# A change to a kernel

A Trainium2 kernel in raw Bass. Each change is traced through the code before it is run; then its result is given, and at the end why.

## The inputs

From the reference program:

~~~python
kernel_name = 'mk_flamingo_gated_d2_seqx_r4_20b055'
~~~

The reference program's inputs, by name, type and shape:

~~~text
x: float32 [8, 256, 512]
ctx_2048: float32 [8, 256, 512]
mask_SxS2_bc0: bool [256, 256]
mask_BxS2_bk0: bool [8, 256]
g_xattn: float32 [2]
g_ffn: float32 [2]
L0_xattn_Wq: float32 [512, 512]
L0_xattn_bq: float32 [512]
L0_xattn_Wk: float32 [128, 512]
L0_xattn_bk: float32 [128]
L0_xattn_Wv: float32 [128, 512]
L0_xattn_bv: float32 [128]
L0_xattn_Wo: float32 [512, 512]
L0_xattn_bo: float32 [512]
L0_ffn_w_fc: float32 [2048, 512]
L0_ffn_w_proj: float32 [512, 2048]
L1_xattn_Wq: float32 [512, 512]
L1_xattn_Wg: float32 [512, 512]
L1_xattn_bg: float32 [512]
L1_xattn_Wkv: float32 [1024, 512]
L1_xattn_Wo: float32 [512, 512]
L1_ffn_w12: float32 [8, 512, 512]
L1_ffn_w3: float32 [8, 512, 256]
L1_ffn_router_w: float32 [8, 512]
L1_ffn_expert_bias: float32 [8]
L1_ffn_sw1: float32 [2048, 512]
L1_ffn_sw2: float32 [2048, 512]
L1_ffn_sw3: float32 [512, 2048]
~~~

## The kernel

This version passes the check below. Parts that the changes do not touch are left out, as marked.

~~~python
from contextlib import ExitStack
import concourse.bass as bass
from concourse import mybir
F32 = mybir.dt.float32
F16 = mybir.dt.float16
U8 = mybir.dt.uint8
I32 = mybir.dt.int32
ALU = mybir.AluOpType
ACT = mybir.ActivationFunctionType
AX_X = mybir.AxisListType.X
P = 128
B, S, D = 8, 256, 512
# ... lines 13 to 15 left out
H0, G0, HD0 = 32, 8, 16
STK = 64
H1, HD1 = 16, 32
F0 = 2048
FS, E, FR = 2048, 8, 256
TOP = 2
NT = (B * S * TOP - E) // P + E
CH = 256
# ... lines 24 to 34 left out
def flamingo(nc, a, out, phases="ABCD"):
    with ExitStack() as ctx:
        used = {}
        def sb(name, shape, dt=F32, stack=None):
            used[name] = used.get(name, 0) + 1
            name = name if used[name] == 1 else f"{name}_{used[name]}"
            return (stack or ctx).enter_context(nc.sbuf_tensor(name, shape, dt))
# ... lines 42 to 59 left out
        bank = [ctx.enter_context(nc.psum_tensor(f"bank{i}", [P, 512], F32)) for i in range(8)]
        def bank16(i):
            return bank[i][:, :].bitcast(F16)
        X = sb("X", [P, TILES, D])
        ident = sb("ident", [P, P])
        ident16 = sb("ident16", [P, P], F16)
# ... lines 66 to 105 left out
        l_ch, l_var, l_rstd, l_nm, l_half = (sem("l_" + n) for n in ("chain", "var", "rstd", "nmean", "half"))
# ... lines 107 to 142 left out
        def ln_mean(dve, kind, b):
            l = nth[(kind, b)]
            dve.wait_ge(l_rstd, l + 1)
            nc.vector.scalar_tensor_tensor(out=n_mean[:, l % 2, :], in0=n_mv[:, l % 2, :, 0], scalar=-1.0,
                                           in1=n_rstd[:, l % 2, :], op0=ALU.mult, op1=ALU.mult).then_inc(l_nm, 1)
# ... lines 148 to 155 left out
        def split(pool, kind, b, t=0):
# ... lines 157 to 161 left out
            nc.gpsimd.tensor_tensor(fcut[:, j % RJ, 1, :], fx[:, j % RJ, :], fcut[:, j % RJ, 0, :],
                                    ALU.subtract).then_inc(j_lo, 1)
# ... lines 164 to 228 left out
def phase_a(nc, a, env):
    sem, bank, bank16, X, ident, ident16, tg = (env[k] for k in (
        "sem", "bank", "bank16", "X", "ident", "ident16", "tg"))
# ... lines 232 to 235 left out
    def sb(name, shape, dt=F32):
        return env["sb"](name, shape, dt, stack=st)
    KV = G0 * HD0
# ... lines 239 to 249 left out
    NST = 3
# ... lines 251 to 271 left out
    madd = sb("a_madd", [P, 2, S], F16)
    maddT = sb("a_maddT", [P, 2, S], F16)
    pad = sb("a_pad", [P, 2, B, 2])
    qs = sb("a_qs", [P, 2, H0, STK], F16)
    qT = sb("a_qT", [P, 2, H0 // 2, S], F16)
    ks = sb("a_ks", [P, 2, G0, 3, STK], F16)
# ... lines 278 to 287 stand in the diff
    pl = sb("a_pl", [P, NP, D], F16)
    rec = sb("a_rec", [P, 2, 2, 8])
    on = sb("a_on", [P, 2, 2, D])
# ... lines 291 to 297 stand in the diff
    k_bin, k_bhi, k_blo, k_bias = (sem("k_" + n) for n in ("bias_in", "bias_hi", "bias_lo", "bias"))
    x_in = [sem(f"n_x{i}") for i in range(3)]
    c_in = [sem(f"n_c{i}") for i in range(2)]
    w_in, o_in, g_tr, g_hi, g_lo = (sem("g_" + n) for n in ("in", "wo_in", "tr", "hi", "lo"))
    o_hi, o_lo, o_tp = (sem("o_" + n) for n in ("hi", "lo", "turned"))
    n_ch, n_var, n_rstd, n_nm, n_nrm, n_half = (sem("n_" + n) for n in (
        "chain", "var", "rstd", "nmean", "normed", "half"))
# ... lines 305 to 307 left out
    s_in = [sem(f"t_in{i}") for i in range(NST)]
    t_use, t_mag, t_part, t_tot, t_red, t_ch = (sem("t_" + n) for n in (
        "use", "mag", "part", "tot", "red", "chain"))
    t_tp = [sem(f"t_turned{i}") for i in range(2)]
# ... lines 312 to 330 stand in the diff
    def cut_piece(b, n):
        if 4 <= b < 7 and n in CUT_AT:
# ... lines 333 to 352 stand in the diff
        r, c = (i - 16) // 4, (i - 16) % 4
        return a["L0_ffn_w_proj"][r * P:(r + 1) * P, c * D:(c + 1) * D]
# ... lines 355 to 359 left out
    with nc.Block() as block:
        @block.sync
        def _(sp):
            def load_ctx(f):
                if f == 1:
                    sp.wait_ge(c_lo, 2)
                if f >= 2:
                    sp.wait_ge(x_lo, 2 * (f - 1))
                for t in range(2):
                    sp.dma_start(fbuf[:, t, :], ctx_tiles[:, 2 * f + t, :]).then_inc(c_in[t], 16)
            def place_ctx(f):
# ... lines 371 to 381 left out
            def place_x(f):
                if f >= 2:
                    sp.wait_ge(ev["Q1"], f - 1)
                for t in range(2):
                    sp.wait_ge(x_lo, 2 * (f - 1) + t + 1)
                    cols = slice(t * P, (t + 1) * P)
                    sp.dma_start_transpose(XTh[:, :, f % 2, cols], fcut[:, t, 0, :]).then_inc(x_tp[f % 2], 16)
                    sp.dma_start_transpose(XTl[:, :, f % 2, cols], fcut[:, t, 1, :]).then_inc(x_tp[f % 2], 16)
            def load_piece(l):
# ... lines 391 to 402 stand in the diff
            sp.dma_start(X[:, 0:2, :], x_tiles[:, 0:2, :]).then_inc(x_in[0], 16)
            load_ctx(0)
# ... lines 405 to 415 left out
            place_ctx(0)
            load_ctx(1)
            sp.dma_start(raw4[:, :, :], a["L0_xattn_Wo"].rearrange("(r p) c -> p r c", p=P)).then_inc(o_in, 16)
# ... lines 419 to 455 stand in the diff
        @block.tensor
        def _(pe):
            pe.sem_inc(ev["AV"], 4)
            def wait(n, b, count=1, per=1):
                pe.wait_ge(ev[n], b * per + count)
            def project(dst, xh, xl, w_h, w_l, b, tt, n, what):
# ... lines 462 to 467 left out
                nc.tensor.matmul(dst, ones2[:, :], bias[:, bias_of[what]], start=False, stop=True).then_inc(ev[n], 1)
            def q_of(b, tt):
                if tt:
# ... lines 471 to 508 stand in the diff
                for r in range(2):
                    last = nc.tensor.matmul(bk[:, r * S:(r + 1) * S], qT[:, par, 2 * g + r, tt * P:(tt + 1) * P],
# ... lines 511 to 532 stand in the diff
                wait("L", b, n + 3, NS)
                into = bank[BAV + g // 2 % 2]
                for r in range(2):
                    for qt in range(2):
# ... lines 537 to 547 stand in the diff
                wait("ON", b, G0 // 2 + 2, G0 // 2)
                for tt in range(2):
                    for k in range(KC):
                        last = nc.tensor.transpose(bank[BM + tt][:, k * P:(k + 1) * P], on[:, b % 2, tt, k * P:(k + 1) * P],
# ... lines 552 to 586 left out
            for k in range(2):
                for t in range(2):
                    last = nc.tensor.transpose(bank16(1)[:, k * S + t * P:k * S + (t + 1) * P],
                                               madd[:, t, k * P:(k + 1) * P], ident16[:, :])
            last.then_inc(k_tr, 1)
# ... lines 592 to 646 stand in the diff
        @block.scalar
        def _(act):
            act.sem_inc(ev["E"], 2)
            def wait(n, b, count=1, per=1):
                act.wait_ge(ev[n], b * per + count)
# ... lines 652 to 680 stand in the diff
                    nc.scalar.activation(oTh[:, tt], bank[BM + tt][:, :].rearrange("p (k c) -> p k c", k=KC), ACT.Copy)\
                      .then_inc(ev[f"hO{tt}"], 1)
            def normal(f, t):
                act.wait_ge(n_nm, f + 1)
                if f:
                    act.wait_ge(c_lo, 2 * f + 2)
                dst = fbuf[:, t, :] if f else stage[:, t, :]
                nc.scalar.activation(dst, X[:, 2 * f + t, :], ACT.Identity, bias=nmean[:, t:t + 1],
                                     scale=rstd[:, t:t + 1]).then_inc(n_nrm, 1)
            def absolute(i):
                act.wait_ge(s_in[i % NST], 16 * (i // NST) + 16)
# ... lines 692 to 695 left out
            def sign(i):
# ... lines 697 to 699 left out
                else:
                    act.wait_ge(t_use, NPIECE - 1 + i)
# ... lines 702 to 704 left out
            nc.scalar.activation(bias[0:1, :], brow[:, :], ACT.Copy).then_inc(k_bhi, 1)
            normal(0, 0)
            normal(0, 1)
            for g in range(8):
                act.wait_ge(g_tr, g + 1)
                if g < 2:
                    dst, src = XTh[:, :, 0, g * P:(g + 1) * P], bank[g][:, :].rearrange("p (k c) -> p k c", k=KC)
                elif g < 6:
                    dst, src = wqh[:, g - 2, :], bank[g][:, :]
                else:
                    dst, src = wkvh[:, 2 * (g - 6):2 * (g - 6) + 2, :], bank[g][:, :].rearrange("p (k c) -> p k c", k=2)
# ... lines 716 to 732 stand in the diff
                    if summed(b, n) is not None:
# ... lines 734 to 750 stand in the diff
        def _(pool):
            pool.sem_inc(ev["L"], 2)
# ... lines 753 to 756 left out
            def deviation(f):
                pool.wait_ge(n_var, f + 1)
                nc.gpsimd.tensor_tensor(rstd[:, :], ve[:, :], mhalf[:, :], ALU.pow).then_inc(n_rstd, 1)
            def ctx_high(f, t):
# ... lines 761 to 767 left out
            def ctx_low(f, t):
                pool.wait_ge(c_hi, 2 * f + t + 1)
                nc.gpsimd.tensor_tensor(fcut[:, t, 1, :], fbuf[:, t, :], fcut[:, t, 0, :],
                                        ALU.subtract).then_inc(c_lo, 1)
            def x_high(f, t):
                pool.wait_ge(n_nrm, 2 * f + t + 1)
                pool.wait_ge(c_tp[f % 2], ct_count(f))
                pool.wait_ge(c_wr, 64 * (f + 1))
                nc.gpsimd.tensor_copy(fcut[:, t, 0, :], fbuf[:, t, :]).then_inc(x_hi, 1)
            def x_low(f, t):
                pool.wait_ge(x_hi, 2 * (f - 1) + t + 1)
                nc.gpsimd.tensor_tensor(fcut[:, t, 1, :], fbuf[:, t, :], fcut[:, t, 0, :],
                                        ALU.subtract).then_inc(x_lo, 1)
            deviation(0)
            for t in range(2):
                ctx_high(0, t)
                ctx_low(0, t)
            deviation(1)
            for t in range(2):
                ctx_high(1, t)
                ctx_low(1, t)
# ... lines 789 to 812 stand in the diff
            for n, credit in (("ON", 2), ("M", 2)):
                dve.sem_inc(ev[n], credit)
            def wait(n, b, count=1, per=1):
                dve.wait_ge(ev[n], b * per + count)
            PER = G0 // 2
            nlink = Chain(dve, n_ch)
            tlink = Chain(dve, t_ch)
            def moments(f):
# ... lines 821 to 832 left out
            def mean(f):
                dve.wait_ge(n_rstd, f + 1)
                nc.vector.scalar_tensor_tensor(out=nmean[:, :], in0=mv[:, :, 0], scalar=-1.0, in1=rstd[:, :],
                                               op0=ALU.mult, op1=ALU.mult).then_inc(n_nm, 1)
            def magnitude(i):
                l = NPIECE + i
                dve.wait_ge(s_in[l % NST], 16 * (l // NST) + 16)
                m = i // 16
                nc.vector.tensor_scalar(stage[:, l % NST, :], stage[:, l % NST, :], scale[:, 2 + m:3 + m], ROUND,
                                        ALU.mult, ALU.add).then_inc(t_mag, 1)
            def scales():
# ... lines 844 to 847 left out
                nc.vector.tensor_tensor(scale[:, 6:7], scale[:, 1:2], tg[:, 2:3], ALU.mult).then_inc(t_red, 1)
            def low_q(b, tt):
                wait(f"hq{tt}", b)
                nc.vector.scalar_tensor_tensor(out=qs[:, tt, :, 2 * HD0:3 * HD0],
# ... lines 852 to 886 stand in the diff
                o = bank[BAV + p % 2][:, 0:16 * (HD0 + 1)].rearrange("p (t h c) -> p t h c", t=2, h=8)
                link(nc.vector.reciprocal(rec[:, p % 2], o[:, :, :, HD0]))
                if b >= 2 and p == 0:
                    wait("To1", b - 2)
                nc.vector.tensor_tensor(on[:, b % 2, :, p * P:(p + 1) * P].rearrange("p t (h c) -> p t h c", h=8),
                                        o[:, :, :, 0:HD0],
                                        rec[:, p % 2].unsqueeze(3).broadcast_to([P, 2, 8, HD0]), ALU.mult)\
                  .then_inc(ev["ON"], 1)
            def low_output(b):
                for tt in range(2):
                    wait(f"hO{tt}", b)
                    nc.vector.tensor_tensor(oTl[:, tt], bank[BM + tt][:, :].rearrange("p (k c) -> p k c", k=KC),
                                            oTh[:, tt], ALU.subtract).then_inc(ev[f"lO{tt}"], 1)
            def residual(b):
                for tt in range(2):
                    wait(f"O{tt}", b)
                    nc.vector.scalar_tensor_tensor(out=X[:, 2 * b + tt, :], in0=bank[BM + tt][:, :], scalar=tg[:, 0:1],
                                                   in1=X[:, 2 * b + tt, :], op0=ALU.mult, op1=ALU.add)\
                      .then_inc(ev[f"x{tt}"], 1)
# ... lines 906 to 912 stand in the diff
            nc.vector.memset(vv[:, :, :, :, HD0:HD0 + 1], 1.0)
            moments(0)
            mean(0)
            nc.vector.memset(ones2[:, :], 1.0)
            dve.wait_ge(k_bhi, 1)
            nc.vector.tensor_tensor(blow[:, :], brow[:, :], bias[0:1, :], ALU.subtract).then_inc(k_blo, 1)
            for g in range(8):
                dve.wait_ge(g_hi, g + 1)
                if g < 2:
                    cols = slice(g * P, (g + 1) * P)
                    dst, hi, src = XTl[:, :, 0, cols], XTh[:, :, 0, cols], bank[g][:, :].rearrange("p (k c) -> p k c", k=KC)
                elif g < 6:
                    dst, hi, src = wql[:, g - 2, :], wqh[:, g - 2, :], bank[g][:, :]
                else:
                    k = slice(2 * (g - 6), 2 * (g - 6) + 2)
                    dst, hi, src = wkvl[:, k, :], wkvh[:, k, :], bank[g][:, :].rearrange("p (k c) -> p k c", k=2)
                nc.vector.tensor_tensor(dst, src, hi, ALU.subtract).then_inc(g_lo, 1)
            dve.wait_ge(k_in, 32)
            nc.vector.tensor_scalar(padf[:, :], pad8[:, :], MASKED, None, ALU.mult).then_inc(k_pad, 1)
            nc.vector.tensor_scalar(madd[:, :, :], m8[:, :, :], MASKED, None, ALU.mult).then_inc(k_m, 1)
            dve.wait_ge(k_tr, 1)
            nc.vector.tensor_scalar(pad[:, :, :, 0], bank[0][:, 0:2 * B].rearrange("p (t b) -> p t b", t=2), -1.0, None,
                                    ALU.mult)
# ... lines 936 to 989 stand in the diff
def phase_b(nc, a, env):
    sem, bank, X, ident, tg = (env[k] for k in ("sem", "bank", "X", "ident", "tg"))
# ... lines 992 to 994 left out
    def sb(name, shape, dt=F32):
        return env["sb"](name, shape, dt, stack=st)
# ... lines 997 to 1035 left out
    with nc.Block() as block:
# ... lines 1037 to 1126 left out
        def _(act):
# ... lines 1128 to 1144 left out
            def high(n):
# ... lines 1146 to 1148 left out
                for g in range(NH):
                    cols = slice(g * D, (g + 1) * D)
                    nc.scalar.activation(hcut[:, n % 2, 0, cols], h32[:, n % 2, cols], ACT.Copy).then_inc(b_hi, 1)
            def high_weight(g):
                w, k = group(g)
                act.wait_ge(w_tr, g + 1)
                nc.scalar.activation(cwh[:, w, k, :], bank[6 + g % 2][:, :], ACT.Copy).then_inc(w_hi, 1)
# ... lines 1156 to 1248 left out
        def _(dve):
# ... lines 1250 to 1278 left out
            def moments(n):
                nc.vector.memset(hold[:, :], 0.0)
                link(nc.vector.bn_aggr(mv[:, n % 2, :], stats[:, n % 2, :, :].rearrange("p h s -> p (h s)")))
                nc.vector.tensor_scalar(ve[:, n % 2:n % 2 + 1], mv[:, n % 2, 1:2], 1e-6, None, ALU.add).then_inc(b_var, 1)
            def mean(n):
                dve.wait_ge(b_rs, n + 1)
                nc.vector.scalar_tensor_tensor(out=rs[:, n % 2, 1:2], in0=mv[:, n % 2, 0:1], scalar=-1.0,
                                               in1=rs[:, n % 2, 0:1], op0=ALU.mult, op1=ALU.mult).then_inc(b_nm, 1)
# ... lines 1287 to 1351 left out
def phase_c(nc, a, env):
    sem, bank, X, ident, tg = (env[k] for k in ("sem", "bank", "X", "ident", "tg"))
# ... lines 1354 to 1357 left out
    def sb(name, shape, dt=F32):
        return env["sb"](name, shape, dt, stack=st)
    WQ, WG, WK, WV, WO = range(5)
    GPH = P // HD1
    VW, AW = P + 1, P + GPH
# ... lines 1363 to 1367 left out
    vv = sb("c_v", [P, 2, KC, VW])
# ... lines 1369 to 1382 left out
    ev = {n: sem("c_" + n) for n in names}
    def ctx_rows(n):
        return slice(n * P, (n + 1) * P)
    def load_ctx(sp, b):
        for t in range(2):
            cols = slice(t * P, (t + 1) * P)
            sp.dma_start_transpose(CTh[:, :, b % 2, cols], ctx_hi[ctx_rows(2 * b + t), :]).then_inc(c_ct[b % 2], 16)
            sp.dma_start_transpose(CTl[:, :, b % 2, cols], ctx_lo[ctx_rows(2 * b + t), :]).then_inc(c_ct[b % 2], 16)
    with nc.Block() as block:
        @block.sync
        def _(sp):
# ... lines 1394 to 1402 left out
            def place_x(b):
                if b >= 2:
                    sp.wait_ge(ev["G1"], b - 1)
                for t in range(2):
                    cols = slice(t * P, (t + 1) * P)
                    env["place"](sp, "x", b, t, XTh[:, :, b % 2, cols], XTl[:, :, b % 2, cols])
# ... lines 1409 to 1461 left out
        def _(pe):
            pe.wait_ge(c_one, 1)
            def wait(n, b):
                pe.wait_ge(ev[n], b + 1)
# ... lines 1466 to 1481 left out
            for b in range(B):
# ... lines 1483 to 1495 left out
                for c in range(KC):
                    dst = bank[0][:, c * VW:(c + 1) * VW] if c < 3 else bank[1][:, 0:VW]
# ... lines 1498 to 1517 left out
                for tt in range(2):
                    wait(f"lG{tt}", b)
                    for c in range(KC):
                        qT = qq[:, c // 2, (c % 2) * 2 * P + tt * P:(c % 2) * 2 * P + (tt + 1) * P]
                        dst = bank[2 + tt][:, c * AW:(c + 1) * AW] if c < 3 else bank[6 + tt][:, 0:AW]
# ... lines 1523 to 1526 left out
        def _(act):
# ... lines 1528 to 1531 left out
            def high_output(b):
                for tt in range(2):
                    act.wait_ge(ev[f"OG{tt}"], b + 1)
                    if b:
                        act.wait_ge(ev[f"tO{tt}"], 32 * b)
                    nc.scalar.activation(ogc[:, tt, 0, :], og[:, tt, :], ACT.Copy).then_inc(ev["hO"], 1)
# ... lines 1538 to 1558 left out
            def wait(n, b):
                dve.wait_ge(ev[n], b + 1)
# ... lines 1561 to 1632 left out
def phase_d(nc, a, env):
    sem, bank, X, ident, tg, three = (env[k] for k in ("sem", "bank", "X", "ident", "tg", "three"))
    XTh, XTl, whs, wls, whd, wld, rows = (env[k] for k in ("XTh", "XTl", "whs", "wls", "whd", "wld", "rows"))
    st = ExitStack()
    def sb(name, shape, dt=F32, stack=None):
        return env["sb"](name, shape, dt, stack=stack or st)
    HC = FR // P
    JC = CH // P
    NS = FS // CH
# ... lines 1642 to 1644 left out
    LAST = NS - 1
# ... lines 1646 to 1683 left out
    before = sb("r_before", [P, TILES, E], F32, rst)
# ... lines 1685 to 1779 left out
        for tt in range(TPB):
# ... lines 1781 to 1802 left out
        for tt in range(TPB):
# ... lines 1804 to 2221 left out
~~~

## The check

Each version is built for the chip and then run in the instruction-level simulator with its race detector on. The run must end, and the outputs must be finite and agree with the reference within bounds. A version can fail by a data race, a semaphore race, a deadlock, NaN or inf, wrong values, a read of memory that it has not written, or a refusal by the build. The simulator fills memory that was never written with NaN and refuses most reads of bytes that still belong to an earlier tile.

## Change 1, to the kernel above

~~~diff
--- before.py
+++ after.py
@@ -278,10 +278,10 @@
     kn, kp = ks[:, :, :, 0, :], ks[:, :, :, 1, :]
     kT = sb("a_kT", [P, 2, 2 * G0, S], F16)
     VW = 2 * HD0 + 1
-    vv = sb("a_v", [P, 2, 2, G0, VW], F16)
-    mx = sb("a_mx", [P, 2, 2, H0 // 2])
-    nmx = sb("a_nmx", [P, 2, H0], F16)
-    nT = sb("a_nT", [H0, 2, P], F16)
+    vv = sb("a_v", [P, 3, 2, G0, VW], F16)
+    mx = sb("a_mx", [P, 2, 2, 2, H0 // 4])
+    nmx = sb("a_nmx", [P, 2, 2, H0 // 2], F16)
+    nT = sb("a_nT", [H0 // 2, 2, 2 * P], F16)
     NP = 4
     prob = sb("a_prob", [P, 2, D])
     ph = sb("a_ph", [P, NP, D], F16)
@@ -291,7 +291,7 @@
     oTh = sb("a_oTh", [P, 2, KC, P], F16)
     oTl = sb("a_oTl", [P, 2, KC, P], F16)
     names = ("Q0", "Q1", "KV0", "KV1", "hq0", "hq1", "lq0", "lq1", "hk0", "hk1",
-             "lk0", "lk1", "hv0", "hv1", "lv0", "lv1", "tq", "tk", "cq", "ck", "S", "M", "nm0", "nm1",
+             "lk0", "lk1", "hv0", "hv1", "lv0", "lv1", "tq", "tk", "cq", "ck", "S", "M", "nm",
              "nt", "nc", "ng", "ST", "E", "L", "AV", "ON", "To0", "To1", "hO0", "hO1", "lO0", "lO1", "O0", "O1", "x0", "x1", "ch")
     ev = {n: sem("a_" + n) for n in names}
     k_in, k_ch, k_pad, k_tr, k_m = (sem("k_" + n) for n in ("in", "chain", "pad", "tr", "mask"))
@@ -312,19 +312,19 @@
     NS = 2 * G0 * 2
     LAG = 3
     BST, BAV, BS, BM = 0, 2, 4, 6
-    PQ, PK = (0, 3), (1, 4)
-    TQ, TK = (6, 8), (7, 9)
-    FIRST, LAST = 10, 29
+    PQ, PK = (10, 14), (12, 16)
+    TURN0, TURN1 = 19, 0
+    NEG0, NEG1 = 18, 4
+    OTURN, OUT = 5, (7, 8)
     NORM = LAG + 8
-    OTURN, OUT = 11, (13, 14)
     NPIECE = 32
     ROUND = 12582912.0
-    SUM_AT = [15, 17, 19, 21, 23, 25, 27, 29]
-    CUT_AT = [15, 18, 20, 22, 26, 29]
+    SUM_AT = [1, 5, 9, 13, 17, 21, 25, 29]
+    CUT_AT = [1, 6, 11, 17, 23, 28]
     LAST_AT = [1, 3, 5, 7, 9, 11, 13, 15, 17, 19, 21, 23, 25, 27]
     def which(m):
         u = m % 16
-        return m // 16, 2 * (u // 4) + u % 2, u // 2 % 2
+        return u // 8, 4 * (m // 16) + 2 * (u // 4 % 2) + u % 2, u // 2 % 2
     def summed(b, n):
         if b < 4 and n in SUM_AT:
             return 8 * b + SUM_AT.index(n)
@@ -333,20 +333,13 @@
             return 6 * (b - 4) + CUT_AT.index(n)
         if b == 7 and n in LAST_AT:
             return 18 + LAST_AT.index(n)
-    def due(n):
-        if not FIRST <= n < LAST:
-            return range(0)
-        return range((n - FIRST) * NS // (LAST - FIRST), (n + 1 - FIRST) * NS // (LAST - FIRST))
-    NEGS = tuple(next(n for n in range(NS) if due(n).stop >= m) + 2 for m in (NS // 2, NS))
-    assert NEGS[1] < NS
-    NEGU = [max(u for u, n in enumerate(at) if n <= NEGS[0]) for at in (CUT_AT, SUM_AT)]
     def xt_count(f):
         return 64 * (f // 2 + f % 2)
     def ct_count(f):
         return 64 * (f // 2 + 1)
     def bodies(body):
         for b in range(B):
-            body(b, b % 2, b < B - 1)
+            body(b, b % 2, b < B - 1, b < B - 2)
     def wpiece(i):
         if i < 16:
             return a["L0_ffn_w_fc"][i * P:(i + 1) * P, :]
@@ -391,12 +384,12 @@
                 if l >= NST:
                     sp.wait_ge(t_use, l - NST + 1)
                 sp.dma_start(stage[:, l % NST, :], wpiece(l % NPIECE)).then_inc(s_in[l % NST], 16)
-            def place_maxima(b, tt):
-                sp.wait_ge(ev["nc"], 2 * b + tt + 1)
+            def place_maxima(b, h):
+                sp.wait_ge(ev["nc"], 2 * b + h + 1)
                 for half in range(2):
                     r = 4 * HD0 * half + NEG
-                    sp.dma_start(qT[r:r + 1, b % 2, :, tt * P:(tt + 1) * P],
-                                 nT[half * (H0 // 2):(half + 1) * (H0 // 2), tt, :]).then_inc(ev["ng"], 16)
+                    sp.dma_start(qT[r:r + 1, b % 2, 8 * h:8 * h + 8, :], nT[8 * half:8 * half + 8, h, :])\
+                      .then_inc(ev["ng"], 16)
             def place_piece(i):
                 sp.wait_ge(t_use, NPIECE + i + 1)
                 sp.dma_start_transpose(whome(i), tern[:, i % 2, :]).then_inc(t_tp[i % 2], 16)
@@ -419,37 +412,40 @@
             place_ctx(1)
             sp.dma_start(X[:, 4:16, :], x_tiles[:, 4:16, :]).then_inc(x_in[2], 16)
             place_x(1)
+            load_ctx(2)
             for r in range(KC):
                 sp.wait_ge(o_lo, r + 1)
                 sp.dma_start_transpose(woh[:, :, r * P:(r + 1) * P], cut4[:, r, 0, :]).then_inc(o_tp, 16)
                 sp.dma_start_transpose(wol[:, :, r * P:(r + 1) * P], cut4[:, r, 1, :]).then_inc(o_tp, 16)
+            place_ctx(2)
             sp.wait_ge(g_tr, 2)
             for l in range(NST):
                 load_piece(l)
             sp.wait_ge(o_tp, 16 * 2 * KC)
             place_maxima(0, 0)
+            place_x(2)
             place_maxima(0, 1)
             for b in range(B):
-                f = b + 2
+                f = b + 3
                 if f < B:
                     load_ctx(f)
-                if b < 4:
-                    mine = [(None, 8 * b + j + NST) for j in range(8)]
-                else:
-                    mine = [(i, NPIECE + i + NST) for i in (range(6 * (b - 4), 6 * (b - 3)) if b < 7 else range(18, 32))]
-                if f < B:
-                    place_ctx(f)
-                for u, (i, l) in enumerate(mine):
-                    if u == len(mine) // 3 and f < B:
+                for n in range(NS):
+                    if b and n == NEG1 + 1:
+                        place_maxima(b, 1)
+                    if f < B and n == 10:
+                        place_ctx(f)
+                    if b + 1 < B and n == NEG0 + 1:
+                        place_maxima(b + 1, 0)
+                    if f < B and n == 22:
                         place_x(f)
+                    i = summed(b, n)
+                    if i is not None:
+                        load_piece(i + NST)
+                    i = cut_piece(b, n)
                     if i is not None:
                         place_piece(i)
-                    if l < 2 * NPIECE:
-                        load_piece(l)
-                    if b + 1 < B and u == NEGU[b < 4]:
-                        place_maxima(b + 1, 0)
-                if b + 1 < B:
-                    place_maxima(b + 1, 1)
+                        if NPIECE + i + NST < 2 * NPIECE:
+                            load_piece(NPIECE + i + NST)
             for i in range(2):
                 sp.wait_ge(t_tp[i], 16 * NPIECE // 2)
             sp.wait_ge(c_wr, 64 * B)
@@ -471,38 +467,52 @@
                     wait("lq0", b)
                 elif b:
                     pe.wait_ge(x_tp[b % 2], xt_count(b))
+                    wait("cq", b - 1, 4, 4)
+                if tt == 0 and b >= 2:
+                    wait("nc", b - 2, 2, 2)
+                if tt == 0 and b >= 3:
+                    wait("x0", b - 3)
                 project(bank[BM][:, :], XTh, XTl, wqh, wql, b, tt, f"Q{tt}", "q")
             def kv_of(b, tt):
                 if tt:
                     wait("lv0", b)
                 else:
                     pe.wait_ge(c_tp[b % 2], ct_count(b))
+                    if b:
+                        wait("ck", b - 1, 4, 4)
+                    if b >= 3:
+                        wait("x1", b - 3)
                 project(bank[BM + 1][:, 0:2 * KV], CTh, CTl, wkvh, wkvl, b, tt, f"KV{tt}", "kv")
-            def turn_q(b, tt):
-                for h in range(2):
-                    if tt:
-                        wait("ck", b, h + 1, 4)
-                    else:
-                        wait(("lq1", "lv1")[h], b)
-                    for j in range(8):
-                        c = qs[:, tt, 16 * h + 2 * j:16 * h + 2 * j + 2, :].rearrange("p h c -> p (h c)")
-                        last = nc.tensor.transpose(bank16(BM + h)[:, j * P:(j + 1) * P], c, ident16[:, :])
-                    last.then_inc(ev["tq"], 1)
-            def turn_k(b, tt):
-                wait(f"lk{tt}", b)
-                for h in range(2):
-                    wait("cq", b, 2 * tt + h + 1, 4)
-                    for j in range(8):
-                        c = ks[:, tt, 4 * h + j // 2, 1 - j % 2:3 - j % 2, :].rearrange("p d c -> p (d c)")
-                        last = nc.tensor.transpose(bank16(BM + h)[:, j * P:(j + 1) * P], c, ident16[:, :])
-                    last.then_inc(ev["tk"], 1)
+            def turn_q(b, tt, h):
+                if h == 0 and tt == 0:
+                    wait("lq0", b)
+                    wait("lq1", b)
+                    if b:
+                        wait("nc", b - 1, 1, 2)
+                else:
+                    wait("cq", b, 2 * h + tt, 4)
+                for j in range(8):
+                    c = qs[:, tt, 16 * h + 2 * j:16 * h + 2 * j + 2, :].rearrange("p h c -> p (h c)")
+                    last = nc.tensor.transpose(bank16(BM)[:, j * P:(j + 1) * P], c, ident16[:, :])
+                last.then_inc(ev["tq"], 1)
+            def turn_k(b, tt, h):
+                if h == 0 and tt == 0:
+                    wait("lk0", b)
+                    wait("lk1", b)
+                    wait("lv1", b)
+                else:
+                    wait("ck", b, 2 * h + tt, 4)
+                for j in range(8):
+                    c = ks[:, tt, 4 * h + j // 2, 1 - j % 2:3 - j % 2, :].rearrange("p d c -> p (d c)")
+                    last = nc.tensor.transpose(bank16(BM + 1)[:, j * P:(j + 1) * P], c, ident16[:, :])
+                last.then_inc(ev["tk"], 1)
             def scores(b, par, m):
                 tt, g, half = which(m)
                 bk = bank[BS + m % 2]
                 wait("M", b, m + 1, NS)
-                if m == 0:
-                    wait("ck", b, 4, 4)
-                    wait("cq", b, 4, 4)
+                if m % 16 == 0:
+                    wait("ck", b, 2 + m // 8, 4)
+                    wait("cq", b, 2 + m // 8, 4)
                 if half == 0:
                     nc.tensor.matmul(bk[:, :].rearrange("p (r k) -> p r k", r=2), ident16[:, :],
                                      madd[:, tt, :].unsqueeze(1).broadcast_to([P, 2, S]), start=True, stop=True)
@@ -511,22 +521,24 @@
                                             kT[:, par, 2 * g + half, :], start=False, stop=True,
                                             skip_group_check=True)
                 last.then_inc(ev["S"], 1)
-            def turn_maxima(b, tt):
-                wait(f"nm{tt}", b)
-                if b >= 2:
-                    wait(f"x{tt}", b - 2)
-                nc.tensor.transpose(bank16(BM + tt)[0:H0, 0:P], nmx[:, tt, :], ident16[:, :]).then_inc(ev["nt"], 1)
+            def turn_maxima(b, h):
+                wait("nm", b, h + 1, 2)
+                for tt in range(2):
+                    last = nc.tensor.transpose(bank16(BM)[0:H0 // 2, tt * P:(tt + 1) * P], nmx[:, h, tt, :], ident16[:, :])
+                last.then_inc(ev["nt"], 1)
             def turned_scores(b, par, n):
                 g, half, kc = n // 4, n // 2 % 2, n % 2
                 bk = bank[BST + n % 2]
                 wait("E", b, n + 1, NS)
+                if n % 16 == 0:
+                    wait("ng", b, 32 + 2 * n, 64)
                 if half == 0:
                     nc.tensor.matmul(bk[:, :].rearrange("p (r k) -> p r k", r=2), ident16[:, :],
                                      maddT[:, kc, :].unsqueeze(1).broadcast_to([P, 2, S]), start=True, stop=True)
                 nc.tensor.matmul(bk[:, :], kT[:, par, 2 * g + half, kc * P:(kc + 1) * P],
                                  qT[:, par, 2 * g:2 * g + 2, :].rearrange("p r q -> p (r q)"),
                                  start=False, stop=True, skip_group_check=True).then_inc(ev["ST"], 1)
-            def times_v(b, par, n):
+            def times_v(b, n):
                 g, half, kc = n // 4, n // 2 % 2, n % 2
                 if n % 8 == 0:
                     wait("ON", b, g // 2 + 1, G0 // 2)
@@ -537,11 +549,11 @@
                         c = (((qt * 2 + g % 2) * 2 + r) * 2 + half) * (HD0 + 1)
                         q = slice((2 * r + qt) * P, (2 * r + qt + 1) * P)
                         first = n % 8 == 0 and r == 0 and qt == 0
-                        nc.tensor.matmul(into[:, c:c + HD0 + 1], ph[:, n % NP, q], vv[:, par, kc, g, 0:HD0 + 1],
+                        nc.tensor.matmul(into[:, c:c + HD0 + 1], ph[:, n % NP, q], vv[:, b % 3, kc, g, 0:HD0 + 1],
                                          start=first, stop=False, skip_group_check=True)
-                        nc.tensor.matmul(into[:, c:c + HD0], ph[:, n % NP, q], vv[:, par, kc, g, HD0 + 1:VW],
+                        nc.tensor.matmul(into[:, c:c + HD0], ph[:, n % NP, q], vv[:, b % 3, kc, g, HD0 + 1:VW],
                                          start=False, stop=False, skip_group_check=True)
-                        last = nc.tensor.matmul(into[:, c:c + HD0 + 1], pl[:, n % NP, q], vv[:, par, kc, g, 0:HD0 + 1],
+                        last = nc.tensor.matmul(into[:, c:c + HD0 + 1], pl[:, n % NP, q], vv[:, b % 3, kc, g, 0:HD0 + 1],
                                                 start=False, stop=(kc == 1), skip_group_check=True)
                 last.then_inc(ev["AV"], 1)
             def turn_output(b):
@@ -592,55 +604,84 @@
             kv_of(0, 0)
             q_of(0, 1)
             kv_of(0, 1)
-            for tt in range(2):
-                wait(f"lq{tt}", 0)
-                turn_q(0, tt)
-                turn_k(0, tt)
+            for h in range(2):
+                for tt in range(2):
+                    turn_q(0, tt, h)
+                    turn_k(0, tt, h)
             for m in range(NS):
+                if m in (2, 10):
+                    q_of(1, m // 8)
+                if m in (6, 14):
+                    kv_of(1, m // 8)
+                if m == 18:
+                    wait("lq1", 1)
+                    turn_maxima(0, 0)
+                if m in (20, 24):
+                    turn_q(1, (m - 20) // 4, 0)
+                if m in (22, 26):
+                    turn_k(1, (m - 22) // 4, 0)
                 scores(0, 0, m)
-            turn_maxima(0, 0)
+            wait("cq", 1, 2, 4)
             turn_maxima(0, 1)
             pe.wait_ge(k_ch, 3)
-            def body(b, par, more):
-                nx = b + 1
-                wait("ng", b, 64, 64)
-                wait("lv0", b)
-                wait("lv1", b)
+            def body(b, par, more, more2):
                 if b == 4:
+                    wait("ck", b + 1, 2, 4)
                     pe.wait_ge(t_part, 1)
                     nc.tensor.matmul(bank[BM + 1][:, 0:2], ones[:, :], sums[:, :], start=True,
                                      stop=True).then_inc(t_tot, 1)
-                for n in range(NS + LAG):
-                    if n < NS:
-                        turned_scores(b, par, n)
+                for n in range(NS):
+                    if n == 0:
+                        wait("lv0", b)
+                        wait("lv1", b)
+                    turned_scores(b, par, n)
                     if n >= LAG:
-                        times_v(b, par, n - LAG)
+                        times_v(b, n - LAG)
+                    elif b:
+                        times_v(b - 1, NS + n - LAG)
+                    if more:
+                        scores(b + 1, 1 - par, n)
+                        if n in (TURN1, TURN1 + 2):
+                            if b == 0 and n == TURN1:
+                                wait("nc", 0, 2, 2)
+                            turn_q(b + 1, (n - TURN1) // 2, 1)
+                        if n in (TURN1 + 1, TURN1 + 3):
+                            if b == 4 and n == TURN1 + 1:
+                                pe.wait_ge(t_red, 1)
+                            turn_k(b + 1, (n - TURN1) // 2, 1)
+                    if b and n == NEG1:
+                        if more:
+                            wait("cq", b + 1, 4, 4)
+                        turn_maxima(b, 1)
                     if b and n == OTURN:
                         if more:
-                            wait("cq", nx, 4, 4)
-                            wait("ck", nx, 4, 4)
+                            wait("ck", b + 1, 4, 4)
+                        wait("nc", b, 2, 2)
+                        if b >= 2:
+                            wait("x1", b - 2)
                         turn_output(b - 1)
                     if b and n in OUT:
                         output(b - 1, OUT.index(n))
-                    if not more:
+                    if more and n == NEG0:
+                        if more2:
+                            wait("lq1", b + 2)
+                        elif b:
+                            wait("x0", b - 1)
+                        turn_maxima(b + 1, 0)
+                    if not more2:
                         continue
                     for tt in range(2):
                         if n == PQ[tt]:
-                            q_of(nx, tt)
+                            q_of(b + 2, tt)
                         if n == PK[tt]:
-                            if b == 4 and tt == 0:
-                                pe.wait_ge(t_red, 1)
-                            kv_of(nx, tt)
-                        if n == TQ[tt]:
-                            wait(f"lq{tt}", nx)
-                            turn_q(nx, tt)
-                        if n == TK[tt]:
-                            turn_k(nx, tt)
-                    for m in due(n - 1):
-                        scores(nx, 1 - par, m)
-                    if n in NEGS:
-                        turn_maxima(nx, NEGS.index(n))
+                            kv_of(b + 2, tt)
+                        if n == TURN0 + 2 * tt:
+                            turn_q(b + 2, tt, 0)
+                        if n == TURN0 + 2 * tt + 1:
+                            turn_k(b + 2, tt, 0)
             bodies(body)
+            for n in range(NS - LAG, NS):
+                times_v(B - 1, n)
             turn_output(B - 1)
             for tt in range(2):
                 output(B - 1, tt)
@@ -652,29 +693,29 @@
             def high_q(b, tt):
                 wait(f"Q{tt}", b)
                 if b:
-                    wait("tq", b - 1, 2 * tt + 2, 4)
+                    wait("tq", b - 1, tt + 3, 4)
                 nc.scalar.activation(qs[:, tt, :, 0:2 * HD0].rearrange("p h (r c) -> p h r c", r=2),
                                      bank[BM][:, :].rearrange("p (h c) -> p h c", h=H0).unsqueeze(2)
                                      .broadcast_to([P, H0, 2, HD0]), ACT.Copy, scale=HD0 ** -0.5)\
                   .then_inc(ev[f"hq{tt}"], 1)
-            def high_kv(b, par, tt):
+            def high_kv(b, tt):
                 wait(f"KV{tt}", b)
                 if b:
-                    wait("tk", b - 1, 2 * tt + 2, 4)
+                    wait("tk", b - 1, tt + 3, 4)
                 k4 = bank[BM + 1][:, 0:KV].rearrange("p (g c) -> p g c", g=G0).unsqueeze(2).broadcast_to([P, G0, 2, HD0])
                 p4, n4 = (t[:, tt, :, 0:3 * HD0].rearrange("p g (r c) -> p g r c", r=3)[:, :, 0:3:2, :] for t in (kp, kn))
-                nc.scalar.activation(vv[:, par, tt, :, 0:HD0], bank[BM + 1][:, KV:2 * KV].rearrange("p (g c) -> p g c", g=G0),
+                nc.scalar.activation(vv[:, b % 3, tt, :, 0:HD0], bank[BM + 1][:, KV:2 * KV].rearrange("p (g c) -> p g c", g=G0),
                                      ACT.Copy).then_inc(ev[f"hv{tt}"], 1)
                 if b == 0:
                     act.wait_ge(k_ch, 2)
                 nc.scalar.activation(ks[:, tt, :, 0:2, ONE], pad[:, tt, b:b + 1, :].broadcast_to([P, G0, 2]), ACT.Copy)
                 nc.scalar.activation(p4, k4, ACT.Copy)
                 nc.scalar.activation(n4, k4, ACT.Copy, scale=-1.0).then_inc(ev[f"hk{tt}"], 1)
-            def take_maxima(b, tt):
-                wait("nt", b, tt + 1, 2)
+            def take_maxima(b, h):
+                wait("nt", b, h + 1, 2)
                 if b:
                     act.wait_ge(ev["ng"], 64 * b)
-                nc.scalar.activation(nT[:, tt, :], bank16(BM + tt)[0:H0, 0:P], ACT.Copy).then_inc(ev["nc"], 1)
+                nc.scalar.activation(nT[:, h, :], bank16(BM)[0:H0 // 2, 0:2 * P], ACT.Copy).then_inc(ev["nc"], 1)
             def high_output(b):
                 for tt in range(2):
                     wait(f"To{tt}", b)
@@ -716,17 +757,20 @@
                 nc.scalar.activation(dst, src, ACT.Copy).then_inc(g_hi, 1)
             for tt in range(2):
                 high_q(0, tt)
-                high_kv(0, 0, tt)
+                high_kv(0, tt)
             normal(1, 0)
             normal(1, 1)
+            for tt in range(2):
+                high_q(1, tt)
+                high_kv(1, tt)
             take_maxima(0, 0)
+            normal(2, 0)
+            normal(2, 1)
             take_maxima(0, 1)
-            def body(b, par, more):
+            def body(b, par, more, more2):
                 for n in range(NS):
-                    if b and n == OTURN + 1:
-                        high_output(b - 1)
                     wait("ST", b, n + 1, NS)
-                    wait("AV", b, n + 1, NS)
+                    act.wait_ge(ev["AV"], b * NS + n + 1)
                     wait("L", b, n + 1, NS)
                     nc.scalar.activation(ph[:, n % NP, :], bank[BST + n % 2][:, :], ACT.Exp)
                     nc.scalar.activation(prob[:, n % 2, :], bank[BST + n % 2][:, :], ACT.Exp).then_inc(ev["E"], 1)
@@ -734,17 +778,21 @@
                         absolute(summed(b, n))
                     if cut_piece(b, n) is not None:
                         sign(cut_piece(b, n))
-                    if b + 2 < B and n in (11, 13):
-                        normal(b + 2, (n - 11) // 2)
-                    if not more:
+                    if b and n == NEG1:
+                        take_maxima(b, 1)
+                    if b and n == OTURN:
+                        high_output(b - 1)
+                    if more and n == NEG0:
+                        take_maxima(b + 1, 0)
+                    if b + 3 < B and n in (11, 13):
+                        normal(b + 3, (n - 11) // 2)
+                    if not more2:
                         continue
                     for tt in range(2):
                         if n == PQ[tt] + 1:
-                            high_q(b + 1, tt)
+                            high_q(b + 2, tt)
                         if n == PK[tt] + 1:
-                            high_kv(b + 1, 1 - par, tt)
-                    if n in NEGS:
-                        take_maxima(b + 1, NEGS.index(n))
+                            high_kv(b + 2, tt)
             bodies(body)
             high_output(B - 1)
         @block.gpsimd
@@ -789,24 +837,31 @@
             for t in range(2):
                 x_high(1, t)
                 x_low(1, t)
+            for t in range(2):
+                ctx_high(2, t)
+                ctx_low(2, t)
             pool.wait_ge(o_in, 16)
             for r in range(KC):
                 nc.gpsimd.tensor_copy(cut4[:, r, 0, :], raw4[:, r, :]).then_inc(o_hi, 1)
                 pool.wait_ge(o_hi, r + 1)
                 nc.gpsimd.tensor_tensor(cut4[:, r, 1, :], raw4[:, r, :], cut4[:, r, 0, :], ALU.subtract).then_inc(o_lo, 1)
+            deviation(2)
+            for t in range(2):
+                x_high(2, t)
+                x_low(2, t)
             FRONT = {2: (ctx_high, 0), 4: (ctx_low, 0), 7: (ctx_high, 1), 9: (ctx_low, 1),
                      14: (x_high, 0), 16: (x_low, 0), 19: (x_high, 1), 21: (x_low, 1)}
-            def body(b, par, more):
+            def body(b, par, more, more2):
                 for n in range(NS):
                     pool.wait_ge(ev["E"], b * NS + n + 3)
                     nc.gpsimd.tensor_tensor(pl[:, n % NP, :], prob[:, n % 2, :], ph[:, n % NP, :],
                                             ALU.subtract).then_inc(ev["L"], 1)
-                    if b + 2 < B:
-                        if n == 1:
-                            deviation(b + 2)
+                    if b + 3 < B:
+                        if n == 5:
+                            deviation(b + 3)
                         if n in FRONT:
                             part_of, t = FRONT[n]
-                            part_of(b + 2, t)
+                            part_of(b + 3, t)
             bodies(body)
         @block.vector
         def _(dve):
@@ -852,35 +907,35 @@
                                                in0=bank[BM][:, :].rearrange("p (h c) -> p h c", h=H0), scalar=HD0 ** -0.5,
                                                in1=qs[:, tt, :, 0:HD0], op0=ALU.mult, op1=ALU.subtract)\
                   .then_inc(ev[f"lq{tt}"], 1)
-            def low_kv(b, par, tt):
+            def low_kv(b, tt):
                 wait(f"hk{tt}", b)
                 k3 = bank[BM + 1][:, 0:KV].rearrange("p (g c) -> p g c", g=G0)
                 nc.vector.tensor_tensor(kn[:, tt, :, HD0:2 * HD0], kp[:, tt, :, 0:HD0], k3, ALU.subtract)
                 nc.vector.tensor_tensor(kp[:, tt, :, HD0:2 * HD0], k3, kp[:, tt, :, 0:HD0],
                                         ALU.subtract).then_inc(ev[f"lk{tt}"], 1)
                 wait(f"hv{tt}", b)
-                nc.vector.tensor_tensor(vv[:, par, tt, :, HD0 + 1:VW],
+                nc.vector.tensor_tensor(vv[:, b % 3, tt, :, HD0 + 1:VW],
                                         bank[BM + 1][:, KV:2 * KV].rearrange("p (g c) -> p g c", g=G0),
-                                        vv[:, par, tt, :, 0:HD0], ALU.subtract).then_inc(ev[f"lv{tt}"], 1)
-            def take(b, par, tt, what):
-                dst, n, c = (qT, "tq", "cq") if what == "q" else (kT, "tk", "ck")
-                for h in range(2):
-                    wait(n, b, 2 * tt + h + 1, 4)
-                    nc.vector.tensor_copy(dst[:, par, 8 * h:8 * h + 8, tt * P:(tt + 1) * P],
-                                          bank16(BM + h).rearrange("p (j q) -> p j q", j=8)).then_inc(ev[c], 1)
+                                        vv[:, b % 3, tt, :, 0:HD0], ALU.subtract).then_inc(ev[f"lv{tt}"], 1)
+            def take(b, tt, h, what):
+                dst, src, n, c = (qT, BM, "tq", "cq") if what == "q" else (kT, BM + 1, "tk", "ck")
+                wait(n, b, 2 * h + tt + 1, 4)
+                nc.vector.tensor_copy(dst[:, b % 2, 8 * h:8 * h + 8, tt * P:(tt + 1) * P],
+                                      bank16(src).rearrange("p (j q) -> p j q", j=8)).then_inc(ev[c], 1)
             def maxima(b, m):
                 tt, g, half = which(m)
+                h = m // 16
                 wait("S", b, m + 1, NS)
-                nc.vector.tensor_reduce(mx[:, tt, half, 2 * g:2 * g + 2],
+                nc.vector.tensor_reduce(mx[:, h, tt, half, 2 * (g % 4):2 * (g % 4) + 2],
                                         bank[BS + m % 2][:, :].rearrange("p (r k) -> p r k", r=2), AX_X, ALU.max)\
                   .then_inc(ev["M"], 1)
                 if m % 16 == 15:
                     wait("M", b, m + 3, NS)
                     if b:
-                        wait("nt", b - 1, tt + 1, 2)
-                    nc.vector.tensor_scalar(nmx[:, tt, :], mx[:, tt, :, :].rearrange("p e h -> p (e h)"), -1.0, None,
-                                            ALU.mult)\
-                      .then_inc(ev[f"nm{tt}"], 1)
+                        wait("nt", b - 1, h + 1, 2)
+                    nc.vector.tensor_scalar(nmx[:, h, :, :].rearrange("p t e -> p (t e)"),
+                                            mx[:, h].rearrange("p t e j -> p (t e j)"), -1.0, None, ALU.mult)\
+                      .then_inc(ev["nm"], 1)
             def normalise(link, b, p):
                 wait("AV", b, 8 * p + 8 + NP, NS)
                 wait("ON", b, p + 1, G0 // 2)
@@ -906,7 +961,7 @@
             klink = Chain(dve, k_ch)
             nc.vector.memset(qs[:, :, :, :], 0.0)
             nc.vector.memset(ks[:, :, :, :, :], 0.0)
-            klink(nc.vector.memset(mx[:, :, :], 0.0))
+            klink(nc.vector.memset(mx[:, :, :, :, :], 0.0))
             nc.vector.memset(qs[:, :, :, ONE:ONE + 1], 1.0)
             nc.vector.memset(kp[:, :, :, NEG:NEG + 1], 1.0)
             nc.vector.memset(kn[:, :, :, NEG:NEG + 1], -1.0)
@@ -936,54 +991,68 @@
             klink(nc.vector.tensor_copy(pad[:, :, :, 1], bank[0][:, 0:2 * B].rearrange("p (t b) -> p t b", t=2)))
             dve.wait_ge(k_tr, 2)
             klink(nc.vector.tensor_copy(maddT[:, :, :], bank16(1)[:, 0:2 * S].rearrange("p (t q) -> p t q", t=2)))
+            moments(1)
+            mean(1)
             for tt in range(2):
                 low_q(0, tt)
-                low_kv(0, 0, tt)
-            for tt in range(2):
-                take(0, 0, tt, "q")
-                take(0, 0, tt, "k")
-            moments(1)
-            mean(1)
+                low_kv(0, tt)
+            for h in range(2):
+                for tt in range(2):
+                    take(0, tt, h, "q")
+                    take(0, tt, h, "k")
             for m in range(NS):
+                if m == 4:
+                    moments(2)
+                if m == 8:
+                    mean(2)
+                if m in (4, 12):
+                    low_q(1, m // 8)
+                if m in (8, 16):
+                    low_kv(1, m // 8 - 1)
+                if m in (21, 25):
+                    take(1, (m - 21) // 4, 0, "q")
+                if m in (23, 27):
+                    take(1, (m - 23) // 4, 0, "k")
                 maxima(0, m)
-            def body(b, par, more):
+            def body(b, par, more, more2):
                 link = Chain(dve, ev["ch"], b * PER)
-                nx = b + 1
                 if b == 4:
                     scales()
                 for n in range(NS):
+                    if b and n == 3:
+                        normalise(old[0], b - 1, G0 // 2 - 1)
+                    if n >= NORM and (n - NORM) % 8 == 0:
+                        normalise(link, b, (n - NORM) // 8)
                     if b and n == OTURN + 1:
                         low_output(b - 1)
                     if b and n == OUT[1] + 1:
                         residual(b - 1)
-                    if n >= NORM and (n - NORM) % 8 == 0:
-                        normalise(link, b, (n - NORM) // 8)
-                    if b + 2 < B and n == 0:
-                        moments(b + 2)
-                    if b + 2 < B and n == 3:
-                        mean(b + 2)
+                    if b + 3 < B and n == 4:
+                        moments(b + 3)
+                    if b + 3 < B and n == 8:
+                        mean(b + 3)
                     if cut_piece(b, n) is not None:
                         magnitude(cut_piece(b, n))
-                    if not more:
+                    if more:
+                        maxima(b + 1, n)
+                        if TURN1 <= n < TURN1 + 4:
+                            take(b + 1, (n - TURN1) // 2, 1, "qk"[(n - TURN1) % 2])
+                    if not more2:
                         continue
                     for tt in range(2):
                         if n == PQ[tt] + 1:
-                            low_q(nx, tt)
+                            low_q(b + 2, tt)
                         if n == PK[tt] + 1:
-                            low_kv(nx, 1 - par, tt)
-                    for tt in range(2):
-                        if n == TQ[tt]:
-                            take(nx, 1 - par, tt, "q")
-                        if n == TK[tt]:
-                            take(nx, 1 - par, tt, "k")
-                    for m in due(n):
-                        maxima(nx, m)
-                normalise(link, b, G0 // 2 - 1)
-                assert link.n == PER, link.n
+                            low_kv(b + 2, tt)
+                    if TURN0 <= n < TURN0 + 4:
+                        take(b + 2, (n - TURN0) // 2, 0, "qk"[(n - TURN0) % 2])
+                old[0] = link
                 if b == 3:
                     dve.wait_ge(t_use, NPIECE)
                     nc.vector.reduce_sum(sums[:, :], part[:, :].rearrange("p (m u) -> p m u", m=2), AX_X).then_inc(t_part, 1)
+            old = [None]
             bodies(body)
+            normalise(old[0], B - 1, G0 // 2 - 1)
             low_output(B - 1)
             residual(B - 1)
     st.close()
~~~

### Trace

1. Hunks in order.
   - Buffers: `vv` gets 3 slots. `mx`, `nmx` and `nT` are keyed by head half h. `nm0`/`nm1` become `nm`.
   - Schedule: PQ/PK/TURN/NEG constants, a new `which`, `due` removed, `more2` added.
   - SP: `place_maxima(b, h)` writes `qT[r, b%2, 8h:8h+8]` and increments `ng`; the batch loop is rewritten; ctx/x of f=2 come early.
   - PE: q turns use bank 6 only and k turns bank 7 only. `turn_maxima` uses bank 6. `turned_scores` waits `ng` at 32+2n. `times_v` spills three trips into the next batch. Projections run two batches ahead.
   - ACT, Pool and DVE follow: `take_maxima(b, h)`, `normal(b+3)`, `FRONT` for b+3, `take(b, tt, h)`, `maxima` with h, and the last normalise at n=3.

2. Maxima layout. `which(m)`: u=m%16, tt=u//8, g=4*(m//16)+2*(u//4%2)+u%2. m=0 gives (0,0,0), m=15 gives (1,3,1), m=16 gives (0,4,0). So h=0 covers g 0..3 for both tt. `mx[h,tt,half,2*(g%4)..]` flattens to 16 columns per tt, half major. The transpose gives 16 rows × 256 columns. `nT[8*half:8*half+8, h, :]` then goes to the 8 pairs `8h..8h+7`, which are the pairs 2g+r. Shapes agree: 8×256 on each side, in f16.

3. Could the NEG row be overwritten by a take, or be read by scores of its own batch? `take` of half h precedes `scores` at m%16==0, which waits ck and cq at 2+m//8 (2, then 4). `nm` number h+1 follows maxima m=15 or 31. Scores of half h are over before that row is placed.

4. Third `vv` slot. In body b, `high_kv(b+2)` at n=11, 13... in detail PK+1 = 13 and 17, writes slot (b+2)%3 = (b-1)%3. Its last reader is `times_v(b-1, 31)` at PE n=2. ACT's exp wait `AV >= 32b+n+1` with credit 4 at n=13 requires 32b+10 completed trips, well beyond it.

5. `qT`/`kT` slots. `take(b+2, tt, 0)` at n=19..22 writes pairs 0..7 of slot b%2. `turned_scores(b)` reads those only for n<16, and `turn_q` is issued after them on PE, where matmuls complete in order; `tq` carries that order. Half 1 is taken in body b+1 at n=0..3, after all of batch b's turned scores.

6. Bank 6 in a middle batch, b=3.
   - Turn q at n=0,2; `wait("cq", b+1, 4, 4)` precedes `turn_maxima(3,1)` at n=4.
   - `wait("nc", b, 2, 2)` precedes `turn_output(2)` at n=5.
   - Output n=7, residual n=9 increments x0; `q_of(5,0)` waits x0 of 2.
   - `wait("lq1", 5)` precedes `turn_maxima(4,0)` at n=18.
   - `wait("nc", 4, 1, 2)` precedes `turn_q(5,0,0)`.

   Bank 7: `ck` at 4 before `turn_output`, x1 before `kv_of`, lv1 before `turn_k`. In the tail b=6, `wait("x0", b-1)` replaces lq1. Each change of user has its wait.

7. Is there a cycle in the steady loop?
   - `turned_scores(b,n)` needs exp n-2. Exp n needs trip n-4 of `times_v`, issued at PE n-1.
   - `times_v(b,0)` at n=3 needs ON of (b-1, p=2), done at DVE n=27 earlier. `times_v(b,8)` at n=11 needs p=3, done at DVE n=3, whose AV target is trip 31 at PE n=2.
   - `turn_output` at n=5 needs the same p=3.
   - `turned_scores` n=16 needs ng 64: PE n=4, ACT n=4, SP n=5.
   - Pool `ctx_low` at n=9 precedes ACT `normal` at n=11. SP `place_ctx` at n=10 precedes Pool `x_high` at n=14, and x_low at 21 precedes `place_x` at 22.

   No cycle.

8. Prologue. PE `q_of(1,0)` at m=2, DVE `low_q(1,0)` at m=4; `q_of(1,1)` at m=10 needs only that. `kv_of` at 6 and 14 against `low_kv` at 8 and 16. `turn_maxima(0,0)` at m=18 needs maxima 15. SP's `place_x(2)` needs x_lo 3, hence `normal(2,0)`, which ACT runs after `take_maxima(0,0)`; SP placed nothing that ACT needs there. It drains.

9. Weight pieces at b=4. PE waits ck of batch 5 at 2, already taken in body 3, then `t_part`, which DVE gives at the end of body 3. `scales()` follows, and `turn_k` into bank 7 waits `t_red`. SP loads l=i+3 after t_use i+1. No stall.

10. Now the counts of `ng`. Each `place_maxima` issues two DMAs of +16, so a batch gives 64. `turned_scores` waits 64b+32 at n=0 and 64b+64 at n=16. Can the first be met by another increment? For b>=1: `place_maxima(b,1)` needs nc 2b+2, from `take_maxima(b,1)` after ACT's exp n=4, which needs ST of n=4, which PE issues after its 64b+32 wait. So h=1 cannot contribute early. The next batch's h=0 is held by ACT's `wait_ge(ev["ng"], 64 * b)` in `take_maxima`.

11. The same question for b=0. SP runs `place_maxima(0,0)`, `place_x(2)`, `place_maxima(0,1)`. The last waits only nc>=2. That comes from `take_maxima(0,1)`, where `if b:` skips the ng wait. It needs nt 2, from `turn_maxima(0,1)`, which stands on PE before `bodies(body)`, thus before the wait `ng >= 32`. `place_x(2)` waits Q1 and x_lo, and none of their printed sources waits on `ng`. So all four DMAs, 64 increments, may be in flight while PE waits for 32. The replaced code waited for the whole 64 there, with all four DMAs counted.

12. Does issue on one SP queue save it? The Trainium skill's DMA page says completion is not FIFO per issuing engine, and that two DMAs in flight on one semaphore can meet a wait before the earlier one has landed. With early increments of `place_maxima(0,1)` filling part of the 32, PE passes. It could then read `qT[:, 0, 0:2, :]` with the half-1 NEG row of (0,0) still being written. Timing makes this unlikely, since `place_x(2)` sits between, but nothing orders it. The wait `nc` 2 at n==TURN1 comes after `turned_scores(0,0,0)` and would not order the DMAs' landing either.

13. Weighing. Layout, slots, bank handoffs and the steady schedule close. The remaining fault is the first `ng` wait of batch 0: a partial count of 32 that increments of both `place_maxima(0,0)` and `place_maxima(0,1)` can meet. A data race on the NEG row follows from it, but the semaphore is where it shows first. The forecast is a semaphore race at PE's first `ng` wait; the main doubt is whether the detector orders DMAs of one queue.

Verdict before the run: it fails with a semaphore race (chance of passing: 24 in 100).

### Result

The version failed with a semaphore race.

~~~text
SemaphoreRace: SP (I-174) increments semaphore 142:a_ng from 32 to 48 and is not ordered after PE (I-924)'s wait for it >= 32, which can be met by SP (I-164) (incremented it to 16), SP (I-165) (incremented it to 32) and also by SP (I-165) (incremented it to 32) and this update: on hardware the wait may pass after either.
~~~

## Trying a fix

Steps 11 and 12 found this. I-164 and I-165 are `place_maxima(0, 0)`, I-174 is the first DMA of `place_maxima(0, 1)`, and I-924 is PE's first `ng` wait. SP must wait for 32 before I-174; step 10 shows later batches already ordered.

~~~diff
--- before.py
+++ after.py
@@ -425,4 +425,5 @@
             place_maxima(0, 0)
             place_x(2)
+            sp.wait_ge(ev["ng"], 32)
             place_maxima(0, 1)
             for b in range(B):
~~~

SP's wait counts both DMAs of `place_maxima(0, 0)` in full, and no other DMA raises `ng` before it. The increments to 48 and 64 therefore follow the ones that PE's wait for 32 counts. Those two DMAs need no later SP work, so no cycle is added. The counts stay 64 per batch. The remaining risk is a second fault hidden by this message, likely at a handoff on left-out lines. Chance of passing: 77 in 100.

The patched version passed the check.

The run confirms that `sp.wait_ge(ev["ng"], 32)` gives the missing order and that no other fault stops the version; the patched version was not run on a chip. It cures the fault and gives up the overlap of the two pairs of batch 0. "SP must wait" is too strong: PE could wait for 64 at b=0, n=0, or ACT for 32 before `nT[:, 1, :]` is written.

## Why change 1 failed

The rule for DMA increments of +16 and a `>=` wait: an increment that the wait did not count is safe only when it is ordered after the wait, or after the increments that the wait counted. It is in the message, which lets the wait pass after either update. The Trainium skill's DMA page gives the same hazard for two DMAs in flight on one semaphore. Before the change, `wait("ng", b, 64, 64)` needed all four DMAs. By that page a chip could read a stale NEG row of `qT`; not run.

The trace in hindsight. The forecast was right. Steps 11 and 12 decided it, and they hold: four DMAs and 64 increments may be in flight while PE waits for 32, and issue on one SP queue does not put their completions in order.

Recounted: `ng` 64 a batch, three trips spilled, `AV` at least 32b+10 trips at n=13, and `x0` of batch 2 as a wait for 3. Step 4 first writes "n=11, 13" and sets 13 and 17 itself, which `PK` confirms.

The doubt in step 13, whether the detector orders DMAs of one queue, is settled: it does not take that order for this pair. Step 12's "unlikely" is a guess about timing. Steps 8 and 9 rest in part on left-out lines.

To carry over. When a wait for all of a group's DMA increments is cut into partial waits on the same semaphore, check for each threshold, the first trip above all, that every later DMA on it is ordered after the wait or after the increments that the wait counts.
